# A change to a kernel

A Trainium2 kernel in raw Bass. Each change is traced through the code before it is run; then its result is given, and at the end why.

## The inputs

From the reference program:

~~~python
kernel_name = 'mk_perceiver_d1_seqx_r8_30aa33'
~~~

The reference program's inputs, by name, type and shape:

~~~text
x: float32 [32, 64, 128]
ctx_1024: float32 [32, 1601, 128]
_lenS2: int32 [32]
L0_xattn_Wq: float32 [128, 1024]
L0_xattn_Wk: float32 [128, 1024]
L0_xattn_Wv: float32 [128, 1024]
L0_xattn_Wo: float32 [1024, 128]
L0_xattn_q_norm_w: float32 [64]
L0_xattn_k_norm_w: float32 [64]
L0_attn_w_qkv: float32 [128, 3072]
L0_attn_w_out: float32 [1024, 128]
L0_ffn_w_gate: float32 [384, 128]
L0_ffn_w_up: float32 [384, 128]
L0_ffn_w_down: float32 [128, 384]
~~~

## The kernel

This version passes the check below. Parts that the changes do not touch are left out, as marked.

~~~python
from contextlib import ExitStack
import concourse.bass as bass
from concourse import mybir
F32 = mybir.dt.float32
F32R = mybir.dt.float32r
I32 = mybir.dt.int32
ALU = mybir.AluOpType
ACT = mybir.ActivationFunctionType
AX_X = mybir.AxisListType.X
P = 128
B, L, D = 32, 64, 128
S = 1601
H, HD = 16, 64
HL = H * L
HALF = 512
PAIRS = H // 2
TILES = B * L // P
NC = (S + P - 1) // P
LAST = S - (NC - 1) * P
FF = 384
QBLOCK = 32
EPS = 1e-5
MASKED = -1e30
QMAX = 32767.0
WMAX = 7.0
TINY = 1e-12
ROUND = 12582912.0
EXP_LN = "natural_log_exp_and_others"
def rows_of(c):
    return P if c < NC - 1 else LAST
def bc(ap, shape):
    return ap.unsqueeze(2).to_broadcast(shape)
class Turns:
    def __init__(self, sem, slots, per=1):
        self.sem, self.slots, self.per = sem, slots, per
    def start(self, eng):
        eng.sem_inc(self.sem, self.slots * self.per)
    def ended(self, t, steps=None):
        return (t + self.slots) * self.per + (self.per if steps is None else steps)
    def reusable(self, t):
        return t * self.per + self.per
def newton(dve, v, y, t, out, done, base):
    dve.tensor_tensor(t, y, y, ALU.mult).then_inc(done, 1)
    dve.wait_ge(done, base + 1)
    dve.scalar_tensor_tensor(out=t, in0=t, scalar=-0.5, in1=v, op0=ALU.mult, op1=ALU.mult).then_inc(done, 1)
    dve.wait_ge(done, base + 2)
    dve.scalar_tensor_tensor(out=out, in0=t, scalar=1.5, in1=y, op0=ALU.add, op1=ALU.mult).then_inc(done, 1)
def skewed(eng, tiles, ahead, now):
    ahead(0, 0)
    with eng.Fori(0, tiles // 2 - 1) as i:
        for s in range(2):
            ahead(i * 2 + s + 1, 1 - s)
            now(i * 2 + s, s)
    ahead(tiles - 1, 1)
    now(tiles - 2, 0)
    now(tiles - 1, 1)
# ... lines 57 to 59 left out
    first = 8 * (k // 2) + k % 2
# ... lines 61 to 63 left out
def prepare(nc, sem, keep, x, Wq, Wk, q_norm_w, k_norm_w, lens, qs1, qs2):
    ident, mask = keep
    with ExitStack() as ctx:
        def sb(name, shape, dt=F32):
            return ctx.enter_context(nc.sbuf_tensor(name, shape, dt))
        def ps(name, shape):
            return ctx.enter_context(nc.psum_tensor(name, shape, F32))
# ... lines 71 to 73 left out
        stat = sb("p_stat", [P, 6, TILES])
# ... lines 75 to 92 left out
        bank = [ps(f"p_bank{i}", [P, HALF]) for i in range(8)]
        x_in, w_in, consts = sem("p_x_in"), sem("p_w_in"), sem("p_consts")
# ... lines 95 to 109 left out
        stored = [Turns(sem(f"p_stored{s}"), 1, 32) for s in range(2)]
        block = ctx.enter_context(nc.Block())
        @block.sync
        def _(sp):
            sp.dma_start(xall[:, :].rearrange("p (t d) -> p t d", d=D),
                         x.rearrange("b l d -> (b l) d").rearrange("(t p) d -> p t d", p=P)).then_inc(x_in, 16)
            sp.dma_start(wk[:, :], Wk).then_inc(w_in, 16)
            sp.dma_start(wq[:, :], Wq).then_inc(w_in, 16)
            for half in range(2):
                rows = slice(half * HD, (half + 1) * HD)
                sp.dma_start(qkw[rows, 0:1], q_norm_w.rearrange("(p o) -> p o", o=1)).then_inc(w_in, 16)
                sp.dma_start(qkw[rows, 1:2], k_norm_w.rearrange("(p o) -> p o", o=1)).then_inc(w_in, 16)
            sp.dma_start(len_i[:, :], lens.rearrange("(o n) -> o n", o=1).to_broadcast([P, B])).then_inc(w_in, 16)
            for s in range(2):
                stored[s].start(sp)
            with sp.Fori(0, TILES // 2) as i:
                for s in range(2):
                    sp.wait_ge(lo_ready.sem, lo_ready.ended(i * 2 + s))
                    for part, dram in ((hi, qs1), (lo, qs2)):
                        sp.dma_start(dram[bass.ds(i * 4 + 2 * s, 2), :, :].rearrange("b d n -> d b n"),
                                     part[:, s, :].bitcast(F32).rearrange("p (b n) -> p b n", b=2)).then_inc(stored[s].sem, 16)
            for s in range(2):
                sp.wait_ge(stored[s].sem, stored[s].ended(TILES // 2 - 1))
        @block.gpsimd
        def _(pool):
            pool.memset(ident[:, :], 0.0).then_inc(consts, 1)
            pool.iota(row_i[:, :], [[P, NC]], base=0, channel_multiplier=1).then_inc(msk, 1)
            pool.wait_ge(consts, 1)
            pool.affine_select(out=ident[:, :], in_=ident[:, :], compare_op=ALU.not_equal, fill=1.0,
                               base=0, pattern=[[-1, P]], channel_multiplier=1).then_inc(consts, 1)
            pool.wait_ge(xn_ready, 1)
            with pool.Fori(0, TILES // 2) as i:
                for s in range(2):
                    t = i * 2 + s
                    pool.wait_ge(xt_ps.sem, xt_ps.reusable(t))
                    pool.tensor_copy(xslot[:, s, :], xn[:, bass.ds(t * D, D)]).then_inc(x_slot, 1)
        @block.scalar
        def _(act):
            act.preload_act_table_set(EXP_LN)
            act.wait_ge(ln, 6)
            act.activation(stat[:, 4, :], stat[:, 3, :], ACT.Ln).then_inc(ln_log, 1)
            act.wait_ge(ln_log, 1)
            act.activation(stat[:, 4, :], stat[:, 4, :], ACT.Exp, scale=-0.5).then_inc(ln_exp, 1)
            act.wait_ge(msk, 2)
            for half in range(2):
                act.wait_ge(wkt_ps, half + 1)
                act.activation(wkT[:, half * HALF:(half + 1) * HALF], bank[half][:, :], ACT.Copy,
                               scale=qkw[:, 2:3]).then_inc(wkt_ready, 1)
            q_sq.start(act)
            qt_ready.start(act)
            with act.Fori(0, TILES // 2) as i:
                for s in range(2):
                    t = i * 2 + s
                    for half in range(2):
                        act.wait_ge(q_ps.sem, q_ps.ended(t, half + 1))
                        act.activation(q[:, bass.ds(t * HL + half * HALF, HALF)], bank[2 * s + half][:, :],
                                       ACT.Copy).then_inc(q_saved, 1)
                        act.wait_ge(q_sum.sem, q_sum.reusable(t))
                        act.activation(sq[:, half * HALF:(half + 1) * HALF], bank[2 * s + half][:, :],
                                       ACT.Square).then_inc(q_sq.sem, 1)
            act.wait_ge(qv, 1)
            act.activation(qstat[:, 1, :], qstat[:, 0, :], ACT.Ln).then_inc(qlog, 1)
            act.wait_ge(qlog, 1)
            act.activation(qstat[:, 1, :], qstat[:, 1, :], ACT.Exp, scale=-0.5).then_inc(qexp, 1)
            def copy_qT(t, s):
                act.wait_ge(abs_ps.sem, abs_ps.reusable(t))
                for half in range(2):
                    act.wait_ge(qt_ps.sem, qt_ps.ended(t, half + 1))
                    act.activation(qT[:, s, half * HALF:(half + 1) * HALF], bank[half][:, :],
                                   ACT.Copy).then_inc(qt_ready.sem, 1)
            def high_parts(t, s):
                act.wait_ge(stored[s].sem, stored[s].reusable(turn_of(t, s)))
                for k in range(4):
                    act.wait_ge(abs_ps.sem, abs_ps.ended(t, k + 1))
                    act.activation(heads_of(hi, s, k), as_heads(bank[2 + k]), ACT.Copy).then_inc(hi_ready, 1)
            skewed(act, TILES, copy_qT, high_parts)
# ... lines 186 to 303 left out
LAG = 6
CREDIT = 2 * NC
# ... lines 306 to 319 left out
def cross_attention(nc, sem, keep, ctx_in, Wk, qs1, qs2, ut_out):
    ident, mask = keep
    RING, PRING = 4, 3
    G = HL // P
    UW = D + 1
    with ExitStack() as ctx:
        def sb(name, shape, dt=F32):
            return ctx.enter_context(nc.sbuf_tensor(name, shape, dt))
        def ps(name, shape):
            return ctx.enter_context(nc.psum_tensor(name, shape, F32))
# ... lines 330 to 356 left out
        wk_in, w_hi_ready, w_ready, ones_ready = sem("wk_in"), sem("w_hi_ready"), sem("w_ready"), sem("ones_ready")
# ... lines 358 to 367 left out
        logged = Turns(sem("logged"), CREDIT)
# ... lines 369 to 384 left out
        block = ctx.enter_context(nc.Block())
        def half(h):
            return slice(h * HALF, (h + 1) * HALF)
        def scores_at(p, c, at=0, width=HL):
            return t_sb[0:rows_of(c), bass.ds((p % 2) * (NC * HL) + (c * HL + at), width)]
        @block.sync
        def _(sp):
            def load_stage(p, c):
                s = slot_of(c, RING)
                sp.wait_ge(turned.sem, turned.ended(p * NC + c - back(c, RING)))
                sp.dma_start(stage[0:rows_of(c), s, :],
                             ctx_in[bass.ds(p, 1), c * P:c * P + rows_of(c), :].rearrange("b p d -> (b p) d")
                             ).then_inc(stage_in[s], 16)
            def load_q(p):
                for part, dram in ((q_hi, qs1), (q_lo, qs2)):
                    sp.dma_start(part[:, bass.ds((p % 2) * HL, HL)].bitcast(F32),
                                 dram[bass.ds(p, 1), :, :].rearrange("b d n -> (b d) n")).then_inc(q_in, 16)
            def step(p, c, on):
                if on.scores:
                    load_stage(p, c)
                if c == 5 and on.scores and not (isinstance(p, int) and p == B - 1):
                    sp.wait_ge(scored.sem, scored.ended(p * NC - 1))
                    sp.wait_ge(q_in, p * 32 + 32)
                    load_q(p + 1)
                if c == 9 and on.scores:
                    sp.wait_ge(valued.sem, valued.ended(p * NC - NC - 1))
                    if not isinstance(p, int) or p > 0:
                        sp.wait_ge(rows_in, p * 32)
                    dest = rows1[:, bass.ds((p % 2) * (NC * UW), NC * UW)].rearrange("p (c e) -> p c e", e=UW)
                    src = ctx_in[bass.ds(p, 1), :, :]
                    sp.dma_start(dest[:, 0:NC - 1, 0:D],
                                 src[:, 0:(NC - 1) * P, :].rearrange("b (c p) d -> p (b c) d", p=P)).then_inc(rows_in, 16)
                    sp.dma_start(dest[0:LAST, NC - 1, 0:D],
                                 src[:, (NC - 1) * P:S, :].rearrange("b p d -> (b p) d")).then_inc(rows_in, 16)
            sp.dma_start(u_sb[:, :], Wk).then_inc(wk_in, 16)
            load_q(0)
            each_step(sp, step)
            sp.wait_ge(ut_stored.sem, ut_stored.ended(B - 1))
        @block.gpsimd
        def _(pool):
            def pair(n, c):
                r = rows_of(c)
                pool.wait_ge(squared.sem, squared.ended(n))
                pool.wait_ge(summed.sem, summed.ended(n - 1))
                halves = squares[0:r, :].rearrange("p (h d) -> p h d", d=HD)
                pool.tensor_tensor(pairs[0:r, :].rearrange("p (h d) -> p h d", d=HD // 2),
                                   halves[:, :, 0:HD // 2], halves[:, :, HD // 2:HD], ALU.add
                                   ).then_inc(paired.sem, 1)
            def shift(b, m, c):
                r = rows_of(c)
                if c == 0:
                    pool.wait_ge(best_ready.sem, best_ready.ended(b))
                pool.wait_ge(valued.sem, valued.ended(m - back(c, PRING)))
                pool.tensor_tensor(probs[0:r, slot_of(c, PRING), :], scores_at(b, c),
                                   best_all[0:r, bass.ds((b % 2) * HL, HL)], ALU.subtract
                                   ).then_inc(shifted.sem, 1)
            def step(p, c, on):
                n = p * NC + c
                if on.shift:
                    shift(p - 1 if c + 1 >= LAG else p - 2, n + 1 - NC - LAG, (c + 1 - LAG) % NC)
                if on.next2:
                    pair(n + 2, (c + 2) % NC)
            for turns in (paired, shifted):
                turns.start(pool)
            pair(0, 0)
            pair(1, 1)
            each_step(pool, step)
# ... lines 452 to 697 left out
        self.eng, self.sem, self.n = eng, sem, 0
# ... lines 699 to 702 left out
def layernorm(link, dve, src, out, squares, stat, var_ready, inv_rough, done):
# ... lines 704 to 708 left out
    link(dve.tensor_reduce(stat[:, 2, :], squares, AX_X, ALU.add))
    dve.tensor_scalar(stat[:, 3, :], stat[:, 2, :], 1.0 / D, EPS, ALU.mult, ALU.add).then_inc(var_ready, 1)
    dve.wait_ge(inv_rough, 1)
    link(dve.tensor_tensor(stat[:, 5, :], stat[:, 4, :], stat[:, 4, :], ALU.mult))
    link(dve.scalar_tensor_tensor(out=stat[:, 5, :], in0=stat[:, 5, :], scalar=-0.5, in1=stat[:, 3, :],
                                  op0=ALU.mult, op1=ALU.mult))
    link(dve.scalar_tensor_tensor(out=stat[:, 5, :], in0=stat[:, 5, :], scalar=1.5, in1=stat[:, 4, :],
                                  op0=ALU.add, op1=ALU.mult))
    dve.tensor_tensor(out, out, bc(stat[:, 5, :], full), ALU.mult).then_inc(done, 1)
def rough_inverse_root(act, v, y, ready, logged, done):
    act.wait_ge(ready, 1)
    act.activation(y, v, ACT.Ln).then_inc(logged, 1)
    act.wait_ge(logged, 1)
    act.activation(y, y, ACT.Exp, scale=-0.5).then_inc(done, 1)
def self_attention(nc, sem, ident, x2, x, ut, Wv, Wo, w_qkv, w_out):
    with ExitStack() as ctx:
        def sb(name, shape, dt=F32):
            return ctx.enter_context(nc.sbuf_tensor(name, shape, dt))
        def ps(name):
            return ctx.enter_context(nc.psum_tensor(name, [P, HALF], F32))
# ... lines 729 to 731 left out
        stat = sb("a_stat", [P, 6, TILES])
# ... lines 733 to 753 left out
        sc = [ps(f"a_sc{i}") for i in range(2)]
        tp = [ps(f"a_tp{i}") for i in range(2)]
        ov = [ps(f"a_ov{i}") for i in range(2)]
        w_in, x_in, causal_ready = sem("a_w_in"), sem("a_x_in"), sem("a_causal_ready")
        uT_in = [sem(f"a_uT_in{s}") for s in range(2)]
        wv_turned, wv_saved, wvo_ps, wvo_ready = sem("a_wv_turned"), sem("a_wv_saved"), sem("a_wvo_ps"), sem("a_wvo_ready")
        summed = Turns(sem("a_summed"), 2)
# ... lines 761 to 763 left out
        links, var_ready, logged, inv_rough = sem("a_links"), sem("a_var_ready"), sem("a_logged"), sem("a_inv_rough")
# ... lines 765 to 784 left out
        block = ctx.enter_context(nc.Block())
# ... lines 786 to 791 left out
        def _(sp):
            sp.dma_start(wv[:, :], Wv).then_inc(w_in, 16)
            sp.dma_start(wo[:, :].rearrange("p (g o) -> p g o", o=D), Wo.rearrange("(g p) o -> p g o", p=P)).then_inc(w_in, 16)
            sp.dma_start(wout[:, :].rearrange("p (g o) -> p g o", o=D), w_out.rearrange("(g p) o -> p g o", p=P)).then_inc(w_in, 16)
            sp.dma_start(wqkv[:, :], w_qkv).then_inc(w_in, 16)
            sp.dma_start(x1[:, :].rearrange("p (t d) -> p t d", d=D),
                         x.rearrange("b l d -> (b l) d").rearrange("(t p) d -> p t d", p=P)).then_inc(x_in, 16)
            with sp.Fori(0, TILES // 2) as i:
                for s in range(2):
                    t = i * 2 + s
                    sp.wait_ge(summed.sem, summed.reusable(t))
                    sp.dma_start(uT[:, s, :].rearrange("p (b n) -> p b n", b=2),
                                 ut[bass.ds(t * 2, 2), :, :].rearrange("b d n -> d b n")).then_inc(uT_in[s], 16)
        @block.gpsimd
        def _(pool):
            normed.start(pool)
            pool.memset(causal[:, :], 0.0).then_inc(causal_ready, 1)
            pool.wait_ge(causal_ready, 1)
            pool.affine_select(out=causal[:, :], in_=causal[:, :], compare_op=ALU.is_ge, fill=MASKED, base=0,
                               pattern=[[-1, P]], channel_multiplier=1).then_inc(causal_ready, 1)
            pool.wait_ge(causal_ready, 2)
            pool.memset(causal[L:P, 0:L], MASKED).then_inc(causal_ready, 1)
            pool.wait_ge(causal_ready, 3)
            pool.wait_ge(y_ready, 1)
            def place(t, s):
                pool.wait_ge(y_turned.sem, y_turned.reusable(t))
                pool.tensor_copy(ys[:, s, :], y[:, bass.ds(t * D, D)]).then_inc(y_slot, 1)
            def norm(t, s):
                pool.wait_ge(inv_ready.sem, inv_ready.ended(t))
                p3 = pr[:, s, :].rearrange("p (h j) -> p h j", j=P)
                pool.tensor_tensor(p3, p3, bc(inv[:, s, :], [P, H, P]), ALU.mult).then_inc(normed.sem, 1)
            skewed(pool, TILES, place, norm)
        @block.scalar
        def _(act):
            act.preload_act_table_set(EXP_LN)
            for turns in (sum_saved, qk_ready, exps):
                turns.start(act)
            for h in range(2):
                act.wait_ge(wv_turned, h + 1)
                act.activation(wvT[:, half(h)], work[h][:, :], ACT.Copy).then_inc(wv_saved, 1)
            for k, bank in enumerate((sc[0], sc[1], tp[0], tp[1])):
                act.wait_ge(wvo_ps, k + 1)
                first = 8 * (k // 2) + k % 2
                act.activation(wvo[:, :].rearrange("p (h o) -> p h o", o=D)[:, first:first + 7:2, :],
                               bank[:, :].rearrange("p (h o) -> p h o", o=D), ACT.Copy).then_inc(wvo_ready, 1)
            with act.Fori(0, TILES // 2) as i:
                for s in range(2):
                    t = i * 2 + s
                    act.wait_ge(summed.sem, summed.ended(t))
                    act.wait_ge(sum_turned.sem, sum_turned.reusable(t))
                    act.activation(sumT[:, s, :], ov[s][:, 0:P], ACT.Copy).then_inc(sum_saved.sem, 1)
            rough_inverse_root(act, stat[:, 3, :], stat[:, 4, :], var_ready, logged, inv_rough)
            def ahead(t, s):
                act.wait_ge(sc_ps.sem, sc_ps.reusable(t))
                for k in range(4):
                    act.wait_ge(qk_ps.sem, qk_ps.ended(t, k + 1))
                    to = (qT, kT)[k // 2]
                    act.activation(to[:, s, half(k % 2)], work[(k + 1) % 2][:, :], ACT.Copy).then_inc(qk_ready.sem, 1)
                act.wait_ge(top_ready.sem, top_ready.ended(t))
                for h in range(H):
                    part = pr[:, s, h * P:(h + 1) * P]
                    last = act.activation(part, part, ACT.Exp, bias=top[:, s, h:h + 1],
                                          accum_out=total[:, s, h:h + 1])
                last.then_inc(exps.sem, 1)
            skewed(act, TILES, ahead, lambda t, s: None)
        @block.vector
        def _(dve):
            for turns in (added, v_ready, masked, top_ready, inv_ready, pT_ready, oT_ready, x2_ready):
                turns.start(dve)
            link = Chain(dve, links)
            x3, y3, sq3 = (a[:, :].rearrange("p (t d) -> p t d", d=D) for a in (x1, y, squares))
            dve.wait_ge(x_in, 16)
            with dve.Fori(0, TILES // 2) as i:
                for s in range(2):
                    t = i * 2 + s
                    cols = bass.ds(t * D, D)
                    dve.wait_ge(sum_turned.sem, sum_turned.ended(t))
                    dve.tensor_tensor(x1[:, cols], tp[s][:, 0:D], x1[:, cols], ALU.add).then_inc(added.sem, 1)
            dve.wait_ge(added.sem, added.ended(TILES - 1))
            layernorm(link, dve, x3, y3, sq3, stat, var_ready, inv_rough, y_ready)
            dve.wait_ge(causal_ready, 3)
            def invert(t, s):
                dve.wait_ge(exps.sem, exps.ended(t))
                dve.reciprocal(inv[:, s, :], total[:, s, :]).then_inc(inv_ready.sem, 1)
            def ahead(t, s):
                dve.wait_ge(y_turned.sem, y_turned.ended(t))
# ... lines 878 to 994 left out
                                     start=(g == 0), stop=(g == PAIRS - 1))
                last.then_inc(out_ps.sem, 1)
            skewed(pe, TILES, ahead, now)
def ffn(nc, sem, ident, x2, w_gate, w_up, w_down, out):
    KI = FF // P
    TOK = B * L
    NW = 3 * FF
    NB = NW // QBLOCK
    Q = TOK // HALF
    with ExitStack() as ctx:
        def sb(name, shape, dt=F32):
            return ctx.enter_context(nc.sbuf_tensor(name, shape, dt))
        z = sb("f_z", [P, TILES * D])
        zT = sb("f_zT", [P, TOK])
        stat = sb("f_stat", [P, 6, TILES])
        w = sb("f_w", [P, NW])
        ws = sb("f_ws", [P, 3, NB])
        wT = sb("f_wT", [P, 2 * FF])
        wdT = sb("f_wdT", [P, KI * D])
        up = sb("f_up", [P, KI * TOK])
        gate = sb("f_gate", [P, KI * TOK])
        sig = sb("f_sig", [P, KI * TOK])
        ones = sb("f_ones", [1, P])
        peak = sb("f_peak", [P, 5, 4])
        one = sb("f_one", [1, 5])
        res = sb("f_res", [P, TILES * D])
        bank = [ctx.enter_context(nc.psum_tensor(f"f_bank{i}", [P, HALF], F32)) for i in range(8)]
        w_in, ones_ready = sem("f_w_in"), sem("f_ones_ready")
        links, var_ready, logged, inv_rough, z_ready = (sem(f"f_{n}") for n in
                                                        ("links", "var_ready", "logged", "inv_rough", "z_ready"))
        w_quantized, w_turned, w_saved = sem("f_w_quantized"), sem("f_w_turned"), sem("f_w_saved")
        peak_part, peak_turned, peak_one, peak_spread = (sem(f"f_peak_{n}") for n in ("part", "turned", "one", "spread"))
        z_quantized, z_turned, z_saved = sem("f_z_quantized"), sem("f_z_turned"), sem("f_z_saved")
        proj_ps, proj_saved = sem("f_proj_ps"), sem("f_proj_saved")
        gate_quantized, exp_ready = sem("f_gate_quantized"), sem("f_exp_ready")
        o_quantized, down_ps, res_ready, stored = sem("f_o_quantized"), sem("f_down_ps"), sem("f_res_ready"), sem("f_stored")
        block = ctx.enter_context(nc.Block())
        Z, UP, GATE, SILU, O = range(5)
        @block.sync
        def _(sp):
            for j, weights in enumerate((w_gate, w_up)):
                sp.dma_start(w[:, j * FF:(j + 1) * FF].rearrange("p (k d) -> p k d", d=D),
                             weights.rearrange("(k p) d -> p k d", p=P)).then_inc(w_in, 16)
            sp.dma_start(w[:, 2 * FF:NW], w_down).then_inc(w_in, 16)
            o3 = out.rearrange("b l d -> (b l) d").rearrange("(t p) d -> p t d", p=P)
            for k in range(4):
                sp.wait_ge(res_ready, k + 1)
                sp.dma_start(o3[:, 4 * k:4 * k + 4, :],
                             res[:, k * HALF:(k + 1) * HALF].rearrange("p (t d) -> p t d", d=D)).then_inc(stored, 16)
            sp.wait_ge(stored, 64)
        @block.scalar
        def _(act):
            act.preload_act_table_set(EXP_LN)
            rough_inverse_root(act, stat[:, 3, :], stat[:, 4, :], var_ready, logged, inv_rough)
            for k in range(3):
                act.wait_ge(w_turned, k + 1)
                to = (wT[:, 0:HALF], wT[:, HALF:2 * FF], wdT[:, :])[k]
                act.activation(to, bank[k][:, 0:(HALF, 2 * FF - HALF, KI * D)[k]], ACT.Copy).then_inc(w_saved, 1)
            for k in range(4):
                act.wait_ge(z_turned, k + 1)
                act.activation(zT[:, k * HALF:(k + 1) * HALF], bank[4 + k][:, :], ACT.Copy).then_inc(z_saved, 1)
            for n in range(2 * KI * Q):
                act.wait_ge(proj_ps, n + 1)
                to = (up, gate)[n // (KI * Q)]
                at = n % (KI * Q) * HALF
                act.activation(to[:, at:at + HALF], bank[n % 4][:, :], ACT.Copy).then_inc(proj_saved, 1)
            act.wait_ge(gate_quantized, 1)
            act.activation(sig[:, :], gate[:, :], ACT.Exp, scale=-1.0).then_inc(exp_ready, 1)
        @block.vector
        def _(dve):
            link = Chain(dve, links)
            def find_scale(i, tensor):
                dve.tensor_reduce(peak[:, i, 0:1], tensor, AX_X, ALU.max, apply_absolute_value=True).then_inc(peak_part, 1)
                dve.wait_ge(peak_turned, i + 1)
                dve.tensor_reduce(one[0:1, i:i + 1], bank[7][0:1, 0:P], AX_X, ALU.max).then_inc(peak_one, 1)
                dve.wait_ge(peak_spread, i + 1)
                link(dve.tensor_copy(peak[:, i, 1:2], bank[7][:, P:P + 1]))
                link(dve.tensor_scalar(peak[:, i, 3:4], peak[:, i, 1:2], 1.0 / QMAX, TINY, ALU.mult, ALU.max))
                link(dve.reciprocal(peak[:, i, 2:3], peak[:, i, 3:4]))
            def quantize(i, tensor):
                link(dve.tensor_scalar(tensor, tensor, peak[:, i, 2:3], ROUND, ALU.mult, ALU.add))
                return dve.tensor_scalar(tensor, tensor, -ROUND, peak[:, i, 3:4], ALU.add, ALU.mult)
            dve.memset(ones[:, :], 1.0).then_inc(ones_ready, 1)
            dve.wait_ge(w_in, 48)
            w3 = w[:, :].rearrange("p (b i) -> p b i", i=QBLOCK)
            link(dve.tensor_reduce(ws[:, 0, :], w3, AX_X, ALU.max, apply_absolute_value=True))
            link(dve.tensor_scalar(ws[:, 1, :], ws[:, 0, :], 1.0 / WMAX, TINY, ALU.mult, ALU.max))
            link(dve.reciprocal(ws[:, 2, :], ws[:, 1, :]))
            link(dve.tensor_tensor(w3, w3, bc(ws[:, 2, :], [P, NB, QBLOCK]), ALU.mult))
            link(dve.tensor_scalar(w[:, :], w[:, :], ROUND, -ROUND, ALU.add, ALU.add))
            dve.tensor_tensor(w3, w3, bc(ws[:, 1, :], [P, NB, QBLOCK]), ALU.mult).then_inc(w_quantized, 1)
            layernorm(link, dve, x2[:, :].rearrange("p (t d) -> p t d", d=D), z[:, :].rearrange("p (t d) -> p t d", d=D),
                      res[:, :].rearrange("p (t d) -> p t d", d=D), stat, var_ready, inv_rough, z_ready)
            dve.wait_ge(z_ready, 1)
            find_scale(Z, z[:, :])
            quantize(Z, z[:, :]).then_inc(z_quantized, 1)
            dve.wait_ge(proj_saved, KI * Q)
            find_scale(UP, up[:, :])
            link(quantize(UP, up[:, :]))
            dve.wait_ge(proj_saved, 2 * KI * Q)
            find_scale(GATE, gate[:, :])
            quantize(GATE, gate[:, :]).then_inc(gate_quantized, 1)
            dve.wait_ge(exp_ready, 1)
            link(dve.tensor_scalar(sig[:, :], sig[:, :], 1.0, None, ALU.add))
            link(dve.reciprocal(sig[:, :], sig[:, :]))
            link(dve.tensor_scalar(sig[:, :], sig[:, :], 65536.0, ROUND, ALU.mult, ALU.add))
            link(dve.tensor_scalar(sig[:, :], sig[:, :], -ROUND, 65535.0, ALU.add, ALU.min))
            link(dve.scalar_tensor_tensor(out=gate[:, :], in0=sig[:, :], scalar=2.0 ** -16, in1=gate[:, :],
                                          op0=ALU.mult, op1=ALU.mult))
            find_scale(SILU, gate[:, :])
            link(quantize(SILU, gate[:, :]))
            link(dve.tensor_tensor(gate[:, :], gate[:, :], up[:, :], ALU.mult))
            find_scale(O, gate[:, :])
            quantize(O, gate[:, :]).then_inc(o_quantized, 1)
            for k in range(4):
                dve.wait_ge(down_ps, k + 1)
                part = slice(k * HALF, (k + 1) * HALF)
                dve.tensor_tensor(res[:, part], bank[k][:, :], x2[:, part], ALU.add).then_inc(res_ready, 1)
        @block.tensor
        def _(pe):
            def global_peak(i):
                pe.wait_ge(peak_part, i + 1)
                pe.transpose(bank[7][0:1, 0:P], peak[:, i, 0:1], ident[:, :]).then_inc(peak_turned, 1)
                pe.wait_ge(peak_one, i + 1)
                pe.matmul(bank[7][:, P:P + 1], ones[:, :], one[0:1, i:i + 1], start=True, stop=True).then_inc(peak_spread, 1)
            pe.wait_ge(ones_ready, 1)
            pe.wait_ge(w_quantized, 1)
            for k in range(3):
                for g in range((4, 2, KI)[k]):
                    at = (0, HALF, 2 * FF)[k] + g * P
                    last = pe.transpose(bank[k][:, g * P:(g + 1) * P], w[:, at:at + P], ident[:, :])
                last.then_inc(w_turned, 1)
            global_peak(Z)
            pe.wait_ge(z_quantized, 1)
            for t in range(TILES):
                last = pe.transpose(bank[4 + t // 4][:, (t % 4) * P:(t % 4 + 1) * P], z[:, t * D:(t + 1) * D], ident[:, :])
                if t % 4 == 3:
                    last.then_inc(z_turned, 1)
            pe.wait_ge(w_saved, 3)
            pe.wait_ge(z_saved, 4)
            n = 0
            for first in (KI, 0):
                for k in range(KI):
                    for q in range(Q):
                        if n >= 4:
                            pe.wait_ge(proj_saved, n - 3)
                        pe.matmul(bank[n % 4][:, :], wT[:, (first + k) * P:(first + k + 1) * P],
                                  zT[:, q * HALF:(q + 1) * HALF], start=True, stop=True).then_inc(proj_ps, 1)
                        n += 1
            for i in (UP, GATE, SILU, O):
                global_peak(i)
            pe.wait_ge(o_quantized, 1)
            for t in range(TILES):
                for k in range(KI):
                    last = pe.matmul(bank[t // 4][:, (t % 4) * D:(t % 4 + 1) * D], gate[:, k * TOK + t * P:k * TOK + (t + 1) * P],
                                     wdT[:, k * D:(k + 1) * D], start=(k == 0), stop=(k == KI - 1))
                if t % 4 == 3:
                    last.then_inc(down_ps, 1)
def perceiver_layer(nc, x, ctx_in, lens, xWq, xWk, xWv, xWo, q_norm_w, k_norm_w, w_qkv, w_out, w_gate, w_up, w_down, out):
    with ExitStack() as ctx:
        def sem(name):
            return ctx.enter_context(nc.semaphore(name))
        def scratch(name):
            return nc.dram_tensor(name, (B, D, HL), F32, kind="Internal").ap()
        qs1, qs2, ut = scratch("queries_hi"), scratch("queries_lo"), scratch("u_transposed")
        ident = ctx.enter_context(nc.sbuf_tensor("ident", [P, P], F32))
        with nc.sbuf_tensor("mask", [P, B * NC], F32) as mask:
            keep = (ident, mask)
            prepare(nc, sem, keep, x, xWq, xWk, q_norm_w, k_norm_w, lens, qs1, qs2)
            cross_attention(nc, sem, keep, ctx_in, xWk, qs1, qs2, ut)
        x2 = ctx.enter_context(nc.sbuf_tensor("x2", [P, TILES * D], F32))
        self_attention(nc, sem, ident, x2, x, ut, xWv, xWo, w_qkv, w_out)
        ffn(nc, sem, ident, x2, w_gate, w_up, w_down, out)
_INS = ["x", "ctx_1024", "_lenS2", "L0_xattn_Wq", "L0_xattn_Wk", "L0_xattn_Wv", "L0_xattn_Wo", "L0_xattn_q_norm_w",
        "L0_xattn_k_norm_w", "L0_attn_w_qkv", "L0_attn_w_out", "L0_ffn_w_gate", "L0_ffn_w_up", "L0_ffn_w_down"]
def kernel(**inputs):
    import numpy as _np
    import concourse.bacc as _bacc
    from concourse import mybir as _mybir
    from concourse.bass_utils import run_bass_kernel_spmd as _run
    nc = _bacc.Bacc("TRN2", target_bir_lowering=False, num_devices=1)
    arrays, args = {}, []
    for name in _INS:
        a = _np.ascontiguousarray(inputs[name])
        arrays[f"in_{name}"] = a
        args.append(nc.dram_tensor(f"in_{name}", a.shape, _mybir.dt.from_np(a.dtype), kind="ExternalInput").ap())
    args.append(nc.dram_tensor("out_x", (B, L, D), F32, kind="ExternalOutput").ap())
    perceiver_layer(nc, *args)
    return _run(nc, [arrays], core_ids=[0]).results[0]["out_x"]
~~~

## The check

Each version is built for the chip and then run in the instruction-level simulator with its race detector on. The run must end, and the outputs must be finite and agree with the reference within bounds. A version can fail by a data race, a semaphore race, a deadlock, NaN or inf, wrong values, a read of memory that it has not written, or a refusal by the build. The simulator fills memory that was never written with NaN and refuses most reads of bytes that still belong to an earlier tile.

## Change 1, to the kernel above

~~~diff
--- before.py
+++ after.py
@@ -25,6 +25,8 @@
 WMAX = 7.0
 TINY = 1e-12
 ROUND = 12582912.0
+SIG_ROUND = 192.0
+SIG_MAX = 65535.0 / 65536.0
 EXP_LN = "natural_log_exp_and_others"
 def rows_of(c):
     return P if c < NC - 1 else LAST
@@ -720,7 +722,16 @@
     act.activation(y, v, ACT.Ln).then_inc(logged, 1)
     act.wait_ge(logged, 1)
     act.activation(y, y, ACT.Exp, scale=-0.5).then_inc(done, 1)
-def self_attention(nc, sem, ident, x2, x, ut, Wv, Wo, w_qkv, w_out):
+def quantize_weights(dve, link, w, ws, done):
+    w3 = w[:, :].rearrange("p (b i) -> p b i", i=QBLOCK)
+    blocks = [P, 3 * FF // QBLOCK, QBLOCK]
+    link(dve.tensor_reduce(ws[:, 0, :], w3, AX_X, ALU.max, apply_absolute_value=True))
+    link(dve.tensor_scalar(ws[:, 1, :], ws[:, 0, :], 1.0 / WMAX, TINY, ALU.mult, ALU.max))
+    link(dve.reciprocal(ws[:, 2, :], ws[:, 1, :]))
+    link(dve.tensor_tensor(w3, w3, bc(ws[:, 2, :], blocks), ALU.mult))
+    link(dve.tensor_scalar(w[:, :], w[:, :], ROUND, -ROUND, ALU.add, ALU.add))
+    dve.tensor_tensor(w3, w3, bc(ws[:, 1, :], blocks), ALU.mult).then_inc(done, 1)
+def self_attention(nc, sem, ident, x2, ffn_w, x, ut, Wv, Wo, w_qkv, w_out, w_gate, w_up, w_down):
     with ExitStack() as ctx:
         def sb(name, shape, dt=F32):
             return ctx.enter_context(nc.sbuf_tensor(name, shape, dt))
@@ -754,6 +765,8 @@
         sc = [ps(f"a_sc{i}") for i in range(2)]
         tp = [ps(f"a_tp{i}") for i in range(2)]
         ov = [ps(f"a_ov{i}") for i in range(2)]
+        ws = sb("a_ws", [P, 3, 3 * FF // QBLOCK])
+        ffn_w_in, ffn_w_ready = sem("a_ffn_w_in"), sem("a_ffn_w_ready")
         w_in, x_in, causal_ready = sem("a_w_in"), sem("a_x_in"), sem("a_causal_ready")
         uT_in = [sem(f"a_uT_in{s}") for s in range(2)]
         wv_turned, wv_saved, wvo_ps, wvo_ready = sem("a_wv_turned"), sem("a_wv_saved"), sem("a_wvo_ps"), sem("a_wvo_ready")
@@ -796,6 +809,10 @@
             sp.dma_start(wqkv[:, :], w_qkv).then_inc(w_in, 16)
             sp.dma_start(x1[:, :].rearrange("p (t d) -> p t d", d=D),
                          x.rearrange("b l d -> (b l) d").rearrange("(t p) d -> p t d", p=P)).then_inc(x_in, 16)
+            for j, weights in enumerate((w_gate, w_up)):
+                sp.dma_start(ffn_w[:, j * FF:(j + 1) * FF].rearrange("p (k d) -> p k d", d=D),
+                             weights.rearrange("(k p) d -> p k d", p=P)).then_inc(ffn_w_in, 16)
+            sp.dma_start(ffn_w[:, 2 * FF:3 * FF], w_down).then_inc(ffn_w_in, 16)
             with sp.Fori(0, TILES // 2) as i:
                 for s in range(2):
                     t = i * 2 + s
@@ -860,6 +877,8 @@
                 turns.start(dve)
             link = Chain(dve, links)
             x3, y3, sq3 = (a[:, :].rearrange("p (t d) -> p t d", d=D) for a in (x1, y, squares))
+            dve.wait_ge(ffn_w_in, 48)
+            quantize_weights(dve, link, ffn_w, ws, ffn_w_ready)
             dve.wait_ge(x_in, 16)
             with dve.Fori(0, TILES // 2) as i:
                 for s in range(2):
@@ -995,118 +1014,179 @@
                                      start=(g == 0), stop=(g == PAIRS - 1))
                 last.then_inc(out_ps.sem, 1)
             skewed(pe, TILES, ahead, now)
-def ffn(nc, sem, ident, x2, w_gate, w_up, w_down, out):
+def ffn(nc, sem, ident, x2, w, out):
     KI = FF // P
     TOK = B * L
-    NW = 3 * FF
-    NB = NW // QBLOCK
     Q = TOK // HALF
+    N = KI * Q
+    RB = 6
     with ExitStack() as ctx:
         def sb(name, shape, dt=F32):
             return ctx.enter_context(nc.sbuf_tensor(name, shape, dt))
         z = sb("f_z", [P, TILES * D])
         zT = sb("f_zT", [P, TOK])
         stat = sb("f_stat", [P, 6, TILES])
-        w = sb("f_w", [P, NW])
-        ws = sb("f_ws", [P, 3, NB])
         wT = sb("f_wT", [P, 2 * FF])
         wdT = sb("f_wdT", [P, KI * D])
         up = sb("f_up", [P, KI * TOK])
         gate = sb("f_gate", [P, KI * TOK])
         sig = sb("f_sig", [P, KI * TOK])
         ones = sb("f_ones", [1, P])
-        peak = sb("f_peak", [P, 5, 4])
+        parts = sb("f_parts", [P, 5, N])
+        peak = sb("f_peak", [P, 5, 3])
         one = sb("f_one", [1, 5])
         res = sb("f_res", [P, TILES * D])
         bank = [ctx.enter_context(nc.psum_tensor(f"f_bank{i}", [P, HALF], F32)) for i in range(8)]
-        w_in, ones_ready = sem("f_w_in"), sem("f_ones_ready")
+        ones_ready = sem("f_ones_ready")
         links, var_ready, logged, inv_rough, z_ready = (sem(f"f_{n}") for n in
                                                         ("links", "var_ready", "logged", "inv_rough", "z_ready"))
-        w_quantized, w_turned, w_saved = sem("f_w_quantized"), sem("f_w_turned"), sem("f_w_saved")
+        w_turned, w_saved = sem("f_w_turned"), sem("f_w_saved")
         peak_part, peak_turned, peak_one, peak_spread = (sem(f"f_peak_{n}") for n in ("part", "turned", "one", "spread"))
         z_quantized, z_turned, z_saved = sem("f_z_quantized"), sem("f_z_turned"), sem("f_z_saved")
         proj_ps, proj_saved = sem("f_proj_ps"), sem("f_proj_saved")
-        gate_quantized, exp_ready = sem("f_gate_quantized"), sem("f_exp_ready")
-        o_quantized, down_ps, res_ready, stored = sem("f_o_quantized"), sem("f_down_ps"), sem("f_res_ready"), sem("f_stored")
+        proj_seen = sem("f_proj_seen")
+        gate_rounded, gate_quantized = sem("f_gate_rounded"), sem("f_gate_quantized")
+        sig_ready, sig_quantized = sem("f_sig_ready"), sem("f_sig_quantized")
+        silu_ready, silu_seen, silu_rounded = sem("f_silu_ready"), sem("f_silu_seen"), sem("f_silu_rounded")
+        up_rounded, up_quantized = sem("f_up_rounded"), sem("f_up_quantized")
+        o_ready, o_seen = sem("f_o_ready"), sem("f_o_seen")
+        o_quantized = {e: sem(f"f_o_quantized_{e}") for e in ("dve", "pool")}
+        o_rounded = {e: sem(f"f_o_rounded_{e}") for e in ("dve", "pool")}
+        scale_ready = sem("f_scale_ready")
+        down_ps, res_ready, stored = sem("f_down_ps"), sem("f_res_ready"), sem("f_stored")
         block = ctx.enter_context(nc.Block())
-        Z, UP, GATE, SILU, O = range(5)
+        Z, GATE, UP, SILU, O = range(5)
+        def chunk(n):
+            at = n % KI * TOK + n // KI * HALF
+            return slice(at, at + HALF)
+        def on_pool(n):
+            return n % KI == KI - 1
+        def round_up(eng, i, tensor, cols):
+            return eng.tensor_scalar(tensor[:, cols], tensor[:, cols], peak[:, i, 1:2], ROUND, ALU.mult, ALU.add)
+        def scale_back(eng, i, tensor, cols):
+            return eng.tensor_scalar(tensor[:, cols], tensor[:, cols], -ROUND, peak[:, i, 2:3], ALU.add, ALU.mult)
+        def quantize_o(eng, name):
+            mine = [n for n in range(N) if on_pool(n) == (name == "pool")]
+            for j, n in enumerate(mine):
+                round_up(eng, O, gate, chunk(n)).then_inc(o_rounded[name], 1)
+                eng.wait_ge(o_rounded[name], j + 1)
+                scale_back(eng, O, gate, chunk(n)).then_inc(o_quantized[name], 1)
         @block.sync
         def _(sp):
-            for j, weights in enumerate((w_gate, w_up)):
-                sp.dma_start(w[:, j * FF:(j + 1) * FF].rearrange("p (k d) -> p k d", d=D),
-                             weights.rearrange("(k p) d -> p k d", p=P)).then_inc(w_in, 16)
-            sp.dma_start(w[:, 2 * FF:NW], w_down).then_inc(w_in, 16)
             o3 = out.rearrange("b l d -> (b l) d").rearrange("(t p) d -> p t d", p=P)
-            for k in range(4):
+            for k in range(Q):
                 sp.wait_ge(res_ready, k + 1)
                 sp.dma_start(o3[:, 4 * k:4 * k + 4, :],
                              res[:, k * HALF:(k + 1) * HALF].rearrange("p (t d) -> p t d", d=D)).then_inc(stored, 16)
-            sp.wait_ge(stored, 64)
+            sp.wait_ge(stored, Q * 16)
         @block.scalar
         def _(act):
             act.preload_act_table_set(EXP_LN)
-            rough_inverse_root(act, stat[:, 3, :], stat[:, 4, :], var_ready, logged, inv_rough)
             for k in range(3):
                 act.wait_ge(w_turned, k + 1)
                 to = (wT[:, 0:HALF], wT[:, HALF:2 * FF], wdT[:, :])[k]
                 act.activation(to, bank[k][:, 0:(HALF, 2 * FF - HALF, KI * D)[k]], ACT.Copy).then_inc(w_saved, 1)
-            for k in range(4):
+            rough_inverse_root(act, stat[:, 3, :], stat[:, 4, :], var_ready, logged, inv_rough)
+            act.preload_act_table_set("sigmoid_and_others")
+            for k in range(Q):
                 act.wait_ge(z_turned, k + 1)
-                act.activation(zT[:, k * HALF:(k + 1) * HALF], bank[4 + k][:, :], ACT.Copy).then_inc(z_saved, 1)
-            for n in range(2 * KI * Q):
+                act.activation(zT[:, k * HALF:(k + 1) * HALF], bank[RB - 4 + k][:, :], ACT.Copy).then_inc(z_saved, 1)
+            for n in range(N):
                 act.wait_ge(proj_ps, n + 1)
-                to = (up, gate)[n // (KI * Q)]
-                at = n % (KI * Q) * HALF
-                act.activation(to[:, at:at + HALF], bank[n % 4][:, :], ACT.Copy).then_inc(proj_saved, 1)
-            act.wait_ge(gate_quantized, 1)
-            act.activation(sig[:, :], gate[:, :], ACT.Exp, scale=-1.0).then_inc(exp_ready, 1)
+                act.activation(gate[:, chunk(n)], bank[n % RB][:, :], ACT.Copy).then_inc(proj_saved, 1)
+            for n in range(N):
+                act.wait_ge(proj_ps, N + n + 1)
+                act.activation(up[:, chunk(n)], bank[(N + n) % RB][:, :], ACT.Copy).then_inc(proj_saved, 1)
+                act.wait_ge(gate_quantized, n + 1)
+                act.activation(sig[:, chunk(n)], gate[:, chunk(n)], ACT.Sigmoid).then_inc(sig_ready, 1)
+        @block.gpsimd
+        def _(pool):
+            def quantize_sigmoid(n):
+                pool.wait_ge(sig_ready, n + 1)
+                pool.tensor_scalar(sig[:, chunk(n)], sig[:, chunk(n)], SIG_ROUND, SIG_ROUND + SIG_MAX,
+                                   ALU.add, ALU.min).then_inc(sig_quantized, 1)
+            for n in range(N):
+                pool.wait_ge(gate_rounded, n + 1)
+                scale_back(pool, GATE, gate, chunk(n)).then_inc(gate_quantized, 1)
+                if n >= 2:
+                    quantize_sigmoid(n - 2)
+            quantize_sigmoid(N - 2)
+            quantize_sigmoid(N - 1)
+            pool.wait_ge(scale_ready, UP + 1)
+            for n in range(N):
+                pool.wait_ge(proj_saved, N + n + 1)
+                round_up(pool, UP, up, chunk(n)).then_inc(up_rounded, 1)
+            for n in range(N):
+                pool.wait_ge(up_rounded, n + 1)
+                scale_back(pool, UP, up, chunk(n)).then_inc(up_quantized, 1)
+            pool.wait_ge(scale_ready, SILU + 1)
+            for n in range(N):
+                round_up(pool, SILU, gate, chunk(n)).then_inc(silu_rounded, 1)
+            pool.wait_ge(scale_ready, O + 1)
+            quantize_o(pool, "pool")
         @block.vector
         def _(dve):
             link = Chain(dve, links)
-            def find_scale(i, tensor):
-                dve.tensor_reduce(peak[:, i, 0:1], tensor, AX_X, ALU.max, apply_absolute_value=True).then_inc(peak_part, 1)
+            def find_scale(i, maxima, unit=None):
+                dve.tensor_reduce(peak[:, i, 0:1], maxima, AX_X, ALU.max, apply_absolute_value=True).then_inc(peak_part, 1)
                 dve.wait_ge(peak_turned, i + 1)
                 dve.tensor_reduce(one[0:1, i:i + 1], bank[7][0:1, 0:P], AX_X, ALU.max).then_inc(peak_one, 1)
                 dve.wait_ge(peak_spread, i + 1)
-                link(dve.tensor_copy(peak[:, i, 1:2], bank[7][:, P:P + 1]))
-                link(dve.tensor_scalar(peak[:, i, 3:4], peak[:, i, 1:2], 1.0 / QMAX, TINY, ALU.mult, ALU.max))
-                link(dve.reciprocal(peak[:, i, 2:3], peak[:, i, 3:4]))
-            def quantize(i, tensor):
-                link(dve.tensor_scalar(tensor, tensor, peak[:, i, 2:3], ROUND, ALU.mult, ALU.add))
-                return dve.tensor_scalar(tensor, tensor, -ROUND, peak[:, i, 3:4], ALU.add, ALU.mult)
+                if unit is None:
+                    link(dve.tensor_scalar(peak[:, i, 2:3], bank[7][:, P:P + 1], 1.0 / QMAX, TINY, ALU.mult, ALU.max))
+                    dve.reciprocal(peak[:, i, 1:2], peak[:, i, 2:3]).then_inc(scale_ready, 1)
+                else:
+                    link(dve.tensor_scalar(peak[:, i, 2:3], bank[7][:, P:P + 1], 1.0 / QMAX, unit, ALU.mult, ALU.mult))
+                    link(dve.tensor_scalar(peak[:, i, 2:3], peak[:, i, 2:3], TINY, None, ALU.max))
+                    link(dve.reciprocal(peak[:, i, 1:2], peak[:, i, 2:3]))
+                    dve.tensor_tensor(peak[:, i, 1:2], peak[:, i, 1:2], unit, ALU.mult).then_inc(scale_ready, 1)
+                dve.wait_ge(scale_ready, i + 1)
+            def take_maximum(i, n, source, done):
+                dve.tensor_reduce(parts[:, i, n:n + 1], source, AX_X, ALU.max, apply_absolute_value=True).then_inc(done, 1)
             dve.memset(ones[:, :], 1.0).then_inc(ones_ready, 1)
-            dve.wait_ge(w_in, 48)
-            w3 = w[:, :].rearrange("p (b i) -> p b i", i=QBLOCK)
-            link(dve.tensor_reduce(ws[:, 0, :], w3, AX_X, ALU.max, apply_absolute_value=True))
-            link(dve.tensor_scalar(ws[:, 1, :], ws[:, 0, :], 1.0 / WMAX, TINY, ALU.mult, ALU.max))
-            link(dve.reciprocal(ws[:, 2, :], ws[:, 1, :]))
-            link(dve.tensor_tensor(w3, w3, bc(ws[:, 2, :], [P, NB, QBLOCK]), ALU.mult))
-            link(dve.tensor_scalar(w[:, :], w[:, :], ROUND, -ROUND, ALU.add, ALU.add))
-            dve.tensor_tensor(w3, w3, bc(ws[:, 1, :], [P, NB, QBLOCK]), ALU.mult).then_inc(w_quantized, 1)
             layernorm(link, dve, x2[:, :].rearrange("p (t d) -> p t d", d=D), z[:, :].rearrange("p (t d) -> p t d", d=D),
                       res[:, :].rearrange("p (t d) -> p t d", d=D), stat, var_ready, inv_rough, z_ready)
             dve.wait_ge(z_ready, 1)
             find_scale(Z, z[:, :])
-            quantize(Z, z[:, :]).then_inc(z_quantized, 1)
-            dve.wait_ge(proj_saved, KI * Q)
-            find_scale(UP, up[:, :])
-            link(quantize(UP, up[:, :]))
-            dve.wait_ge(proj_saved, 2 * KI * Q)
-            find_scale(GATE, gate[:, :])
-            quantize(GATE, gate[:, :]).then_inc(gate_quantized, 1)
-            dve.wait_ge(exp_ready, 1)
-            link(dve.tensor_scalar(sig[:, :], sig[:, :], 1.0, None, ALU.add))
-            link(dve.reciprocal(sig[:, :], sig[:, :]))
-            link(dve.tensor_scalar(sig[:, :], sig[:, :], 65536.0, ROUND, ALU.mult, ALU.add))
-            link(dve.tensor_scalar(sig[:, :], sig[:, :], -ROUND, 65535.0, ALU.add, ALU.min))
-            link(dve.scalar_tensor_tensor(out=gate[:, :], in0=sig[:, :], scalar=2.0 ** -16, in1=gate[:, :],
-                                          op0=ALU.mult, op1=ALU.mult))
-            find_scale(SILU, gate[:, :])
-            link(quantize(SILU, gate[:, :]))
-            link(dve.tensor_tensor(gate[:, :], gate[:, :], up[:, :], ALU.mult))
-            find_scale(O, gate[:, :])
-            quantize(O, gate[:, :]).then_inc(o_quantized, 1)
-            for k in range(4):
+            for k in range(Q):
+                cols = slice(k * HALF, (k + 1) * HALF)
+                link(round_up(dve, Z, z, cols))
+                scale_back(dve, Z, z, cols).then_inc(z_quantized, 1)
+            for n in range(N):
+                dve.wait_ge(proj_ps, n + 1)
+                take_maximum(GATE, n, bank[n % RB][:, :], proj_seen)
+            dve.wait_ge(proj_seen, N)
+            find_scale(GATE, parts[:, GATE, :])
+            for n in range(N):
+                dve.wait_ge(proj_saved, n + 1)
+                round_up(dve, GATE, gate, chunk(n)).then_inc(gate_rounded, 1)
+                dve.wait_ge(proj_ps, N + n + 1)
+                take_maximum(UP, n, bank[(N + n) % RB][:, :], proj_seen)
+            dve.wait_ge(proj_seen, 2 * N)
+            find_scale(UP, parts[:, UP, :])
+            for n in range(N + 1):
+                if n < N:
+                    dve.wait_ge(sig_quantized, n + 1)
+                    dve.scalar_tensor_tensor(out=gate[:, chunk(n)], in0=sig[:, chunk(n)], scalar=-SIG_ROUND,
+                                             in1=gate[:, chunk(n)], op0=ALU.add, op1=ALU.mult).then_inc(silu_ready, 1)
+                if n > 0:
+                    dve.wait_ge(silu_ready, n)
+                    take_maximum(SILU, n - 1, gate[:, chunk(n - 1)], silu_seen)
+            dve.wait_ge(silu_seen, N)
+            find_scale(SILU, parts[:, SILU, :])
+            for n in range(N + 1):
+                if n < N:
+                    dve.wait_ge(silu_rounded, n + 1)
+                    dve.wait_ge(up_quantized, n + 1)
+                    dve.scalar_tensor_tensor(out=gate[:, chunk(n)], in0=gate[:, chunk(n)], scalar=-ROUND,
+                                             in1=up[:, chunk(n)], op0=ALU.add, op1=ALU.mult).then_inc(o_ready, 1)
+                if n > 0:
+                    dve.wait_ge(o_ready, n)
+                    take_maximum(O, n - 1, gate[:, chunk(n - 1)], o_seen)
+            dve.wait_ge(o_seen, N)
+            find_scale(O, parts[:, O, :], unit=peak[:, SILU, 2:3])
+            quantize_o(dve, "dve")
+            for k in range(Q):
                 dve.wait_ge(down_ps, k + 1)
                 part = slice(k * HALF, (k + 1) * HALF)
                 dve.tensor_tensor(res[:, part], bank[k][:, :], x2[:, part], ALU.add).then_inc(res_ready, 1)
@@ -1118,33 +1198,36 @@
                 pe.wait_ge(peak_one, i + 1)
                 pe.matmul(bank[7][:, P:P + 1], ones[:, :], one[0:1, i:i + 1], start=True, stop=True).then_inc(peak_spread, 1)
             pe.wait_ge(ones_ready, 1)
-            pe.wait_ge(w_quantized, 1)
             for k in range(3):
                 for g in range((4, 2, KI)[k]):
                     at = (0, HALF, 2 * FF)[k] + g * P
                     last = pe.transpose(bank[k][:, g * P:(g + 1) * P], w[:, at:at + P], ident[:, :])
                 last.then_inc(w_turned, 1)
+            pe.wait_ge(w_saved, 3)
             global_peak(Z)
-            pe.wait_ge(z_quantized, 1)
+            for k in range(Q):
+                pe.wait_ge(z_quantized, k + 1)
+                for j in range(4):
+                    t = 4 * k + j
+                    last = pe.transpose(bank[RB - 4 + k][:, j * P:(j + 1) * P], z[:, t * D:(t + 1) * D], ident[:, :])
+                last.then_inc(z_turned, 1)
+            for n in range(2 * N):
+                q, k = n % N // KI, n // N * KI + n % KI
+                if n < N:
+                    pe.wait_ge(z_saved, max(q + 1, min(n - 1, Q)))
+                if n >= RB:
+                    pe.wait_ge(proj_saved, n - RB + 1)
+                    pe.wait_ge(proj_seen, n - RB + 1)
+                pe.matmul(bank[n % RB][:, :], wT[:, k * P:(k + 1) * P],
+                          zT[:, q * HALF:(q + 1) * HALF], start=True, stop=True).then_inc(proj_ps, 1)
+                if n == N + 1:
+                    global_peak(GATE)
+            for i in (UP, SILU, O):
+                global_peak(i)
             for t in range(TILES):
-                last = pe.transpose(bank[4 + t // 4][:, (t % 4) * P:(t % 4 + 1) * P], z[:, t * D:(t + 1) * D], ident[:, :])
-                if t % 4 == 3:
-                    last.then_inc(z_turned, 1)
-            pe.wait_ge(w_saved, 3)
-            pe.wait_ge(z_saved, 4)
-            n = 0
-            for first in (KI, 0):
-                for k in range(KI):
-                    for q in range(Q):
-                        if n >= 4:
-                            pe.wait_ge(proj_saved, n - 3)
-                        pe.matmul(bank[n % 4][:, :], wT[:, (first + k) * P:(first + k + 1) * P],
-                                  zT[:, q * HALF:(q + 1) * HALF], start=True, stop=True).then_inc(proj_ps, 1)
-                        n += 1
-            for i in (UP, GATE, SILU, O):
-                global_peak(i)
-            pe.wait_ge(o_quantized, 1)
-            for t in range(TILES):
+                if t % 4 == 0:
+                    for name in ("dve", "pool"):
+                        pe.wait_ge(o_quantized[name], sum(on_pool(n) == (name == "pool") for n in range(KI * (t // 4 + 1))))
                 for k in range(KI):
                     last = pe.matmul(bank[t // 4][:, (t % 4) * D:(t % 4 + 1) * D], gate[:, k * TOK + t * P:k * TOK + (t + 1) * P],
                                      wdT[:, k * D:(k + 1) * D], start=(k == 0), stop=(k == KI - 1))
@@ -1163,8 +1246,9 @@
             prepare(nc, sem, keep, x, xWq, xWk, q_norm_w, k_norm_w, lens, qs1, qs2)
             cross_attention(nc, sem, keep, ctx_in, xWk, qs1, qs2, ut)
         x2 = ctx.enter_context(nc.sbuf_tensor("x2", [P, TILES * D], F32))
-        self_attention(nc, sem, ident, x2, x, ut, xWv, xWo, w_qkv, w_out)
-        ffn(nc, sem, ident, x2, w_gate, w_up, w_down, out)
+        ffn_w = ctx.enter_context(nc.sbuf_tensor("ffn_w", [P, 3 * FF], F32))
+        self_attention(nc, sem, ident, x2, ffn_w, x, ut, xWv, xWo, w_qkv, w_out, w_gate, w_up, w_down)
+        ffn(nc, sem, ident, x2, ffn_w, out)
 _INS = ["x", "ctx_1024", "_lenS2", "L0_xattn_Wq", "L0_xattn_Wk", "L0_xattn_Wv", "L0_xattn_Wo", "L0_xattn_q_norm_w",
         "L0_xattn_k_norm_w", "L0_attn_w_qkv", "L0_attn_w_out", "L0_ffn_w_gate", "L0_ffn_w_up", "L0_ffn_w_down"]
 def kernel(**inputs):
~~~

### Trace

1. Hunks in order:
- Constants `SIG_ROUND = 192.0` and `SIG_MAX`.
- `quantize_weights`: touches `ffn_w`, `ws`, `links`, `ffn_w_ready`.
- `self_attention`: gains `a_ws` and two semaphores, three DMAs into `ffn_w` on sync, and a wait of 48 on DVE.
- `ffn`: `f_w` and `f_ws` go; `parts` is added; `peak` has 3 columns; `RB = 6`, `N = 12`; many semaphores are new.
- `ffn` sync loses its loads, and scalar is reordered with a sigmoid table.
- A gpsimd stream is new, DVE works per chunk, and PE uses banks 0 to 5 and bank 7.
- `perceiver_layer` allocates `ffn_w`.

2. Who writes `ffn_w` before the first read? Three DMAs each add 16 to `ffn_w_in`, and DVE waits for 48, the full sum. All six steps of `quantize_weights` except the last go through `link`. The last increments `ffn_w_ready`, which nobody waits on. PE reads `w` in `ffn`'s Block, after self_attention's Block; `x2` crosses the same boundary. Later DVE increments that DVE itself waits for, as at `added`, also follow the quantization in a strict FIFO, so its write is not left in flight at the end.

3. Do the extra links disturb the chain? The chain is built once, and these calls precede the Fori, so the Python count is static. `Chain`'s body and `layernorm`'s first lines are left out. Nothing printed uses `link` inside a Fori.

4. Space. `ffn_w` is 4608 bytes and `a_ws` 432 bytes. The total of self_attention cannot be formed from the printed lines. `ffn` holds about 108 KiB, below 208 KiB. Semaphores: ffn goes from 25 to 37 and self_attention gains 2. They come from the outer context and accumulate, but 14 more is modest against the 256 on the core, of which some are reserved.

5. PE start. Weight transposes use banks 0, 1, 2; `pe.wait_ge(w_saved, 3)` precedes z transposes into banks 2 to 5. Each waits for `z_quantized >= k+1`, and `z[:, 4k..4k+3]` equals columns k*512 to k*512+511, the part just scaled.

6. Projections against z banks, with `max(q + 1, min(n - 1, Q))`:
- n=0 waits 1, bank 0.
- n=2 waits 1, bank 2 (z part 0 saved).
- n=3 waits 2, bank 3.
- n=5 waits 4, bank 5.
- n=11 waits 4.
Each value covers both the zT part read and the bank overwritten.

7. Bank reuse. n=6 waits for `proj_saved >= 1` and `proj_seen >= 1`; n=17 for 12; n=23 for 18. Both semaphores have one incrementing engine each, in program order. `k = n // N * KI + n % KI` gives 0..2 (gate) then 3..5 (up), matching the weight load order. `chunk(n)` for n=5 is 2*2048+512, which agrees with k=2, q=1.

8. Can ACT and DVE conflict on a bank? Both wait for `proj_ps >= n+1`, then ACT copies and DVE reduces the same `bank[n % RB]`, with nothing ordering them. Both only read, so no value depends on order. The Trainium skill's PSUM page says that on silicon even reads against reads in one bank and quadrant raise a collision and can return wrong data. The check here is a simulator with a race detector; whether that flags two reads is not shown. This stays an open risk.

9. Deadlock around `global_peak(GATE)`, placed after n=13. Matmul 13 needs saved and seen 8. DVE sees 12 gate banks before its reduction, and ACT saves 12 gate banks without needing the peak. Both are reachable. Then DVE rounds chunk 0, Pool scales it, ACT saves up 0 and computes sigmoid 0. Matmul 19 needs `proj_saved` 14, ACT's second up copy, which needs only `gate_quantized` 1 and matmul 13. Pool's `quantize_sigmoid(n - 2)` waits for an ACT trip two behind. The last two run after the loop, giving 12. No cycle.

10. Peak indices. Z, GATE, UP, SILU, O are 0 to 4, and both DVE and PE call them in that order. `scale_ready` reaches i+1 once per call. Bank 7 is rewritten only after the next `peak_part`, which follows the DVE read in its queue and its wait.

11. In-place gate. DVE rounds after `proj_saved`, Pool scales after `gate_rounded`, and ACT reads after `gate_quantized`. DVE writes SiLU after `sig_quantized`, which follows `sig_ready`. Pool's SILU rounding waits for `scale_ready` 4, after DVE's `silu_seen` 12. DVE's product waits for `silu_rounded` and `up_quantized`. Each same-engine read after write has a wait: `silu_ready`, `o_ready`, `up_rounded`, `o_rounded`. `parts` is read only after `proj_seen`, `silu_seen` or `o_seen` reaches its count.

12. Values. Is 192 too small a rounding constant? The fp32 spacing in [128, 256) is 2^-16, so adding 192 rounds sigmoid to 1/65536. The cap 193 - 2^-16 is representable, and subtracting 192 is exact. For SILU, gate becomes integer times up, and the missing unit enters O's scale (`bank/QMAX*unit`) and inverse (`unit/scale`). `scale_back` therefore returns true values. The old two-step rounding differs only by fp32 noise.

13. Sigmoid. The skill's ScalarE page names `sigmoid_and_others`, and says cheap functions such as copy are in every set. The switch follows the Ln and Exp; no Exp comes later. The error budget of 40 ULP is below the 2^-16 grid except near ties.

14. Engine legality. All new Pool operands (`gate`, `sig`, `up`, `peak`) are SBUF fp32. DVE's PSUM reads have one PSUM tensor input each. PE operands stay in SBUF.

15. Down projection. For t=0 PE waits for dve 2 and pool 1, for t=12 dve 8 and pool 4: exactly chunks of q up to t//4. Banks 0 to 3 were last read by ACT's up copies, reached through Pool's `proj_saved` 24, `up_quantized` and DVE, and by DVE's maxima, earlier in its queue. `res`, used as squares, is rewritten by DVE only after `down_ps`.

16. Weighing. No certain fault was found. The riskiest new access is the unordered double read of `bank[n % RB]` by ACT and DVE; its overwrite is closed by the pair `proj_saved` and `proj_seen` at n - RB + 1. The read pair itself is not a data race by values, though a strict bank-conflict check would object. The forecast is a pass, with a data-race report as the main alternative.

Verdict before the run: it passes the check (chance of passing: 75 in 100).

### Result

The version failed with a data race.

~~~text
PsumBankConflict: PSUM bank conflict (core 0): Activation READ(f_bank0) and the earlier DVE READ(f_bank0) both use PSUM bank 0, partitions 0-31, and nothing orders them: the earlier instruction is DVE instruction #4342 and engine Activation is only synchronized with DVE instructions through #4341.
Prior Instruction I-7690 : DVE TensorReduce wait:S[f_proj_ps]>=1 out=[dt.float32@f_parts_set+12:[[60, 128], [1, 1]]] in=[dt.float32@f_bank0_set:[[512, 128], [1, 512]]] op=AluOpType.max axis=AxisListType.X apply_absolute_value=True  update:S[f_proj_seen]++1
Current Instruction I-7450 : ACT Activation wait:S[f_proj_ps]>=1 out=[dt.float32@f_gate_set:[[6144, 128], [1, 512]]] in=[dt.float32@f_bank0_set:[[512, 128], [1, 512]], 0, 1, 0] func=ActivationFunctionType.Copy  update:S[f_proj_saved]++1
~~~

## Trying a fix

Step 8 found this: Activation's copy I-7450 and DVE's TensorReduce I-7690 both wait for `f_proj_ps` >= 1 and read `f_bank0` unordered. The `up` loop has the same slip. Each ACT copy must wait for its matching `f_proj_seen` count, 1 to 12, then 13 to 24.

~~~diff
--- before.py
+++ after.py
@@ -1094,7 +1094,9 @@
             for n in range(N):
                 act.wait_ge(proj_ps, n + 1)
+                act.wait_ge(proj_seen, n + 1)
                 act.activation(gate[:, chunk(n)], bank[n % RB][:, :], ACT.Copy).then_inc(proj_saved, 1)
             for n in range(N):
                 act.wait_ge(proj_ps, N + n + 1)
+                act.wait_ge(proj_seen, N + n + 1)
                 act.activation(up[:, chunk(n)], bank[(N + n) % RB][:, :], ACT.Copy).then_inc(proj_saved, 1)
                 act.wait_ge(gate_quantized, n + 1)
~~~

Each ACT copy now follows DVE's maximum of the same bank, and PE already waits for both before overwriting. No cycle appears: up maximum n needs matmul 12 + n and saved gate chunk n; matmul 18 needs up copy 0, which needs matmul 12 and the GATE peak taken after matmul 13. No space is added. What remains is a later fault hidden by this early stop, such as values near sigmoid rounding ties. Chance of passing: 85 in 100.

The patched version passed the check.

The run confirms that `proj_seen` before both ACT copies cures the conflict; it did not test either wait alone, and the patched version was not run on a chip. The cause's "Each ACT copy must wait" is too strong: DVE waiting for ACT would also order them. The patch gives up overlap of the two reads of one bank and lets up copy 0 start only after the GATE scale. The `proj_ps` waits before these copies are now redundant. No other printed place needs mending.

## Why change 1 failed

The deciding rule is that two engines may not use one PSUM bank and quadrant at once, reads against reads included. The message states the conflict, and the Trainium skill's PSUM page gives the rule. Before the change ACT was the only engine that read the projections out of PSUM: `find_scale(UP, up[:, :])` read SBUF after `dve.wait_ge(proj_saved, KI * Q)`.

A run on a chip could go wrong wherever the two reads overlap in time. The PSUM page measured ScalarE-read with VectorE-read on trn2: an error on 20 of 20 executes, with mostly wrong data.

The trace in hindsight. Step 8 found the exact pair and kept it as an open risk, but discounted it: "Both only read, so no value depends on order." The PSUM page it cited contradicts that, since colliding readers mostly get wrong data. Step 8 also said it was not shown whether the check flags two reads. With a rule that includes reads and two identical `proj_ps` waits, there was reason to rate a failure well above the 25 in 100 that the verdict left for it.

Step 16 repeated the error with "not a data race by values". It was right that the `proj_saved` and `proj_seen` pair closes the overwrite, but in the failing version those waits held back PE and did nothing between the readers of one bank. The patched version puts `proj_seen` between them.

Step 4's "about 108 KiB" is also wrong. The buffers allocated in `ffn` total 104128 bytes, about 101.7 KiB. With `ident`, `x2` and `ffn_w` the total is 117440 bytes, about 114.7 KiB. Its conclusion stands.

To carry over. When a change makes two engines use one PSUM bank in the same quadrant, look for waits that order the two accesses, directly or through another engine. A shared wait on the matmul, or PE waiting for both before reuse, does not order two readers, and two reads can collide too.
